# Rescheduling the layernorm, count evacuation, degree and product stages across the five engines of the hand-synchronised GNN kernel

A Trainium2 kernel in raw Bass, reviewed for correctness before it was run.

## The reference

~~~python
import numpy as np
import jax
import jax.numpy as jnp
def _softmax(x, axis=-1):
    return jax.nn.softmax(x, axis=axis)
def _gelu(x):
    return jax.nn.gelu(x, approximate=True)
def _silu(x):
    return jax.nn.silu(x)
def _sigmoid(x):
    return jax.nn.sigmoid(x)
def _layernorm(x, axis=-1, eps=1e-05):
    m = jnp.mean(x, axis=axis, keepdims=True)
    v = jnp.var(x, axis=axis, keepdims=True)
    return (x - m) / jnp.sqrt(v + eps)
def _scatter_add(tgt, idx, src, axis=0):
    return tgt.at[idx].add(src)
def _segment_sum(src, seg, n):
    return jax.ops.segment_sum(src, seg, n)
kernel_name = 'mk_gnn_preln_d1_gnn_r32_3ea862'
def setup_inputs(seed: int=0):
    np.random.seed(seed)
    _w = jnp.asarray
    def _rec_inputs():
        import jax
        import jax.numpy as jnp
        _gk = jax.random.key(seed)
        x = -0.0002928 + 1 * jax.random.normal(jax.random.fold_in(_gk, 1), (512, 256), jnp.float32)
        _s = jax.random.randint(jax.random.fold_in(_gk, 2), (8192,), 0, 512, jnp.int32)
        _d = jax.random.randint(jax.random.fold_in(_gk, 3), (8192,), 0, 512, jnp.int32)
        _loop = jnp.arange(512, dtype=jnp.int32)
        src = jnp.concatenate([_s, _d, _loop])
        dst = jnp.concatenate([_d, _s, _loop])
        _o = jnp.argsort(dst, stable=True)
        src = src[_o]
        dst = dst[_o]
        return (x, src, dst)
    x, src, dst = _rec_inputs()
    def _L0_gnn_setup():
        import jax, jax.numpy as jnp
        import numpy as np
        N_NODES = 512
        N_EDGES = 8192
        D_IN = 256
        D_OUT = 256
        key = jax.random.key(seed)
        k1, k2, k3, k4 = jax.random.split(key, 4)
        x = jax.random.normal(k1, (N_NODES, D_IN), dtype=jnp.float32)
        edge_index = jax.random.randint(k2, (2, N_EDGES), 0, N_NODES, dtype=jnp.int64)
        limit = float(np.sqrt(6.0 / (D_IN + D_OUT)))
        W = jax.random.uniform(k3, (D_OUT, D_IN), minval=-limit, maxval=limit, dtype=jnp.float32)
        B = jax.random.normal(k4, (D_OUT, D_IN), dtype=jnp.float32) * 0.02
        return {'x': x, 'edge_index': edge_index, 'W': W, 'B': B}
    _L0_gnn_all = _L0_gnn_setup()
    _L0_gnn_in = {k: v for k, v in _L0_gnn_all.items() if k in ('W', 'B')}
    del _L0_gnn_all
    return {'x': x, 'src': src, 'dst': dst, 'L0_gnn_W': _L0_gnn_in['W'], 'L0_gnn_B': _L0_gnn_in['B']}
def reference(x, src, dst, L0_gnn_W, L0_gnn_B):
    import jax
    import jax.numpy as jnp
    def _L0_gnn_ref(x, edge_index, W, B):
        import jax, jax.numpy as jnp
        import numpy as np
        N_NODES = 512
        N_EDGES = 8192
        D_IN = 256
        D_OUT = 256
        N = x.shape[0]
        src = edge_index[0]
        dst = edge_index[1]
        A = jnp.zeros((N, N), dtype=x.dtype).at[dst, src].set(1.0)
        deg = jnp.bincount(dst, length=N).astype(x.dtype)
        inv_deg = 1.0 / jnp.where(deg == 0, 1.0, deg)
        propagated = inv_deg[:, None] * (A @ x)
        return propagated @ W.T + x @ B.T
    edge_index = jnp.stack([src, dst])
    h = jnp.maximum(_layernorm(x, axis=-1), 0.0)
    x = x + _L0_gnn_ref(h, edge_index, L0_gnn_W, L0_gnn_B)
    return x
_drawn_inputs = setup_inputs
def setup_inputs(seed=0):
    import zlib
    import numpy as np
    out = dict(_drawn_inputs(seed))
    spreads = {}
    factors = {}
    for name, (base, spread) in spreads.items():
        noise = np.random.default_rng([zlib.crc32(name.encode()), seed]).standard_normal(out[name].shape)
        drawn = base * np.exp(spread * noise) if base else spread * noise
        out[name] = jnp.asarray(drawn.astype(out[name].dtype))
    for name, factor in factors.items():
        out[name] = (out[name] * factor).astype(out[name].dtype)
    return out
~~~

## The kernel before

This version passed the check below.

~~~python
import math
import concourse.bass as bass
import concourse.mybir as mybir
P = 128
N = 512
D = 256
E = 16896
KB = N // P
T = E // P
FC = D // P
COLS = P * KB
EPS = 1e-5
CHUNKS = [3, 6, 9] + [12] * 8 + [9, 6, 3]
STARTS = [sum(CHUNKS[:c]) for c in range(len(CHUNKS) + 1)]
SPREAD = 3.5
def centre(t):
    return (P * t + P / 2) * N / E
def width(c):
    at = [(t + 0.5) / T for t in range(STARTS[c], STARTS[c + 1])]
    stray = max((E - N) ** 0.5 * N / E * (s * (1 - s)) ** 0.5 for s in at)
    return 2 * math.ceil(P * N / E / 2 + 1 + SPREAD * (stray + 0.3))
WIDTHS = [width(c) for c in range(len(CHUNKS))]
LO_AT = [sum(n * w * KB for n, w in zip(CHUNKS[:c], WIDTHS)) for c in range(len(CHUNKS) + 1)]
def chunk_of(t):
    return max(c for c in range(len(CHUNKS)) if STARTS[c] <= t)
def window(t):
    w = WIDTHS[chunk_of(t)]
    return min(max(round(centre(t) - w / 2), 0), N - w), w
LAST_TILE = [max(t for t in range(T) if window(t)[0] < P * (k + 1)) for k in range(KB)]
def build(nc, edges, x, wb, out):
    fp32, bf16, i32, i16 = mybir.dt.float32, mybir.dt.bfloat16, mybir.dt.int32, mybir.dt.int16
    ALU, ACT, AX = mybir.AluOpType, mybir.ActivationFunctionType, mybir.AxisListType
    sb = lambda name, shape, dt: nc.alloc_sbuf_tensor(name, shape, dt)
    pb = lambda name: nc.alloc_psum_tensor(name, [P, COLS], fp32)
    sem = lambda name: nc.alloc_semaphore(name)
    zeros = sb("zeros", [P, COLS], bf16)
    ones = sb("ones", [P, P], fp32)
    ident = sb("ident", [P, P], fp32)
    iota = sb("iota", [P, P], i16)
    iota_all = sb("iota_all", [P, KB * COLS], i16)
    base_i = sb("base_i", [P, T], i32)
    base = sb("base", [P, T], fp32)
    half = sb("half", [P, KB], fp32)
    ed = sb("ed", [P, 2, T], i32)
    lo = sb("lo", [P, T], i16)
    hi2 = sb("hi2", [P, T, 2], i16)
    rel2 = sb("rel2", [P, T, 2], i16)
    key = sb("key", [P, T], fp32)
    off = sb("off", [P, 2, T], fp32)
    unread = sb("unread", [P, 2, T], bf16)
    n_out = sb("n_out", [P, 1], fp32)
    bad = sb("bad", [1, 1], i32)
    hi_hot = sb("hi_hot", [P, T, P], bf16)
    lo_hot = sb("lo_hot", [P, LO_AT[-1]], bf16)
    lo_full = sb("lo_full", [P, KB * COLS], bf16)
    xs = sb("xs", [P, KB, D], fp32)
    xz = sb("xz", [P, KB, D], fp32)
    wbs = sb("wbs", [P, FC, 2 * D], fp32)
    scratch = sb("scratch", [P, 2 * KB, D], bf16)
    nmean = sb("nmean", [P, KB], fp32)
    vsum = sb("vsum", [P, KB], fp32)
    var = sb("var", [P, KB], fp32)
    rstd = sb("rstd", [P, KB], fp32)
    g = sb("g", [P, KB, D], fp32)
    gT = sb("gT", [P, FC, N], fp32)
    parts = [sb(f"y{i}", [P, KB, D], fp32) for i in range(3)]
    upper = [t[:, :, :].bitcast(bf16).rearrange("p k (d h) -> p k d h", h=2)[:, :, :, 1] for t in parts]
    cnt = sb("cnt", [P, KB, COLS], fp32)
    adj = sb("adj", [P, KB, P, KB], bf16)
    pairs = sb("pairs", [P, KB, P, 2], fp32)
    dsum = sb("dsum", [P, KB, P], fp32)
    degc = sb("degc", [P, KB], fp32)
    inv = sb("inv", [P, KB], fp32)
    res = sb("res", [P, KB, D], fp32)
    bank = [pb(f"bank{k}") for k in range(KB)]
    py = [pb(f"py{j}") for j in range(2)]
    pz = [pb(f"pz{j}") for j in range(2)]
    s_x, s_e, s_w = [sem("x01_loaded"), sem("x23_loaded")], sem("edges_loaded"), sem("weights_loaded")
    s_zero, s_iota, s_ident, s_basei, s_half = (sem(n) for n in (
        "zeros_ready", "iota_ready", "ident_ready", "base_iota", "half_ready"))
    s_prep, s_rel, s_hi, s_lo = (sem(n) for n in ("dve_prep", "rel_ready", "hi_ready", "lo_ready"))
    s_off, s_nout = sem("outside_steps"), sem("n_out_ready")
    s_mean, s_g, s_sq, s_var, s_rstd = (sem(n) for n in (
        "mean_ready", "g_ready", "square_ready", "var_ready", "rstd_ready"))
    s_gt, s_gtc, s_y, s_yc, s_y1, s_y2, s_z, s_xz = (sem(n) for n in (
        "gT_in_psum", "gT_ready", "y_in_psum", "y_ready", "y_first_rest",
        "y_second_rest", "z_in_psum", "xz_ready"))
    s_counts, s_cnt, s_adj, s_dsum, s_prod, s_deg, s_inv, s_res, s_out = (sem(n) for n in (
        "counts_in_psum", "counts_ready", "adj_ready", "degree_sums", "product_in_psum",
        "degrees_clamped", "inv_ready", "result_ready", "out_written"))
    s_pair = sem("degree_pairs")
    s_bp, s_bad, s_full, s_used, s_iall = (sem(n) for n in (
        "bad_in_psum", "bad_ready", "full_window_ready", "full_window_used", "iota_all_ready"))
    xv = x.rearrange("(k p) f -> p k f", p=P)
    ov = out.rearrange("(k p) f -> p k f", p=P)
    wv = wb.rearrange("(c p) f -> p c f", p=P)
    with nc.Block() as block:
        @block.sync
        def _(sp):
            sp.dma_start(ed[:, :, :], edges).then_inc(s_e, 16)
            sp.dma_start(xs[:, 2:KB, :], xv[:, 2:KB, :]).then_inc(s_x[1], 16)
            sp.dma_start(wbs[:, :, :], wv).then_inc(s_w, 16)
            def store(k, rnd):
                sp.wait_ge(s_res, rnd * KB + k + 1)
                sp.dma_start(ov[:, k, :], res[:, k, :]).then_inc(s_out, 16)
            for k in range(KB):
                store(k, 0)
            sp.wait_ge(s_out, 16 * KB)
            sp.wait_ge(s_bad, 1)
            with sp.If(sp.value_load(bad[0:1, 0:1], min_val=0, max_val=E) > 0):
                for k in range(KB):
                    store(k, 1)
                sp.wait_ge(s_out, 32 * KB)
        @block.gpsimd
        def _(pool):
            pool.memset(zeros[:, :], 0.0).then_inc(s_zero, 1)
            pool.iota(base_i[:, :], [[P, T]], base=P // 2, channel_multiplier=0).then_inc(s_basei, 1)
            pool.iota(iota[:, :], [[1, P]], base=0, channel_multiplier=0,
                      allow_small_or_imprecise_dtypes=True).then_inc(s_iota, 1)
            pool.memset(ones[:, :], 1.0).then_inc(s_ident, 1)
            pool.memset(half[:, :], -0.5).then_inc(s_half, 1)
            pool.wait_ge(s_ident, 1)
            pool.affine_select(ident[:, :], ones[:, :], [[-1, P]], ALU.is_equal, 0.0, base=0,
                               channel_multiplier=1).then_inc(s_ident, 1)
            pool.wait_ge(s_rel, 1)
            for c in range(len(CHUNKS)):
                a, z, w = STARTS[c], STARTS[c + 1], WIDTHS[c] * KB - 1.0
                pool.tensor_scalar(off[:, 0, a:z], rel2[:, a:z, 0], w, w, ALU.max, ALU.subtract)
            pool.tensor_scalar(off[:, 1, :], rel2[:, :, 0], 0.0, -1.0, ALU.min,
                               ALU.mult).then_inc(s_off, 1)
            pool.wait_ge(s_sq, 1)
            pool.tensor_scalar(var[:, :], vsum[:, :], 1.0 / D, EPS, ALU.mult, ALU.add).then_inc(s_var, 1)
            pool.wait_ge(s_var, 1)
            pool.wait_ge(s_half, 1)
            pool.tensor_tensor(rstd[:, :], var[:, :], half[:, :], ALU.pow).then_inc(s_rstd, 1)
            def split(i, pair):
                ks = slice(2 * pair, 2 * pair + 2)
                pool.tensor_tensor(parts[i + 1][:, ks, :], parts[i][:, ks, :], upper[i][:, ks, :],
                                   ALU.subtract).then_inc((s_y1, s_y2)[i], 1)
            def degree_sum(k, rnd):
                pool.wait_ge(s_cnt, rnd * KB + k + 1)
                if rnd:
                    pool.wait_ge(s_prod, KB)
                c = cnt[:, k, :].rearrange("p (d r) -> p d r", r=KB)
                pool.tensor_tensor(pairs[:, k, :, :], c[:, :, 0:2], c[:, :, 2:4], ALU.add).then_inc(s_pair, 1)
                pool.wait_ge(s_pair, rnd * KB + k + 1)
                pool.tensor_tensor(dsum[:, k, :], pairs[:, k, :, 0], pairs[:, k, :, 1],
                                   ALU.add).then_inc(s_dsum, 1)
            degree_sum(0, 0)
            for pair in range(2):
                pool.wait_ge(s_yc, 2 * pair + 2)
                split(0, pair)
                pool.wait_ge(s_y1, pair + 1)
                split(1, pair)
            for k in range(1, KB):
                degree_sum(k, 0)
            pool.wait_ge(s_bad, 1)
            with pool.If(pool.value_load(bad[0:1, 0:1], min_val=0, max_val=E) > 0):
                pool.iota(iota_all[:, :], [[1, KB * COLS]], base=0, channel_multiplier=0,
                          allow_small_or_imprecise_dtypes=True).then_inc(s_iall, 1)
                for k in range(KB):
                    degree_sum(k, 1)
        @block.scalar
        def _(act):
            act.dma_start(xs[:, 0:2, :], xv[:, 0:2, :]).then_inc(s_x[0], 16)
            for k in range(KB):
                act.wait_ge(s_x[k // 2], 16)
                act.activation(scratch[:, k, :], xs[:, k, :], ACT.Copy, scale=-1.0 / D,
                               accum_out=nmean[:, k:k + 1]).then_inc(s_mean, 1)
            for k in range(KB):
                act.wait_ge(s_mean, k + 1)
                a = act.activation(scratch[:, KB + k, :], xs[:, k, :], ACT.Square, bias=nmean[:, k:k + 1],
                                   accum_out=vsum[:, k:k + 1])
            a.then_inc(s_sq, 1)
            for j in range(FC):
                act.wait_ge(s_gt, j + 1)
                act.activation(gT[:, j, :], py[j][:, :], ACT.Copy).then_inc(s_gtc, 1)
            def y_out(k):
                act.wait_ge(s_y, k // 2 + 1)
                act.activation(parts[0][:, k, :], py[k // 2][:, k % 2 * D:k % 2 * D + D], ACT.Copy,
                               scale=rstd[:, k:k + 1]).then_inc(s_yc, 1)
            def counts_out(k, rnd):
                if rnd:
                    act.wait_ge(s_used, T + 1)
                else:
                    act.wait_ge(s_counts, k + 1)
                act.activation(cnt[:, k, :], bank[k][:, :], ACT.Copy).then_inc(s_cnt, 1)
                if k < KB - 1 and not rnd:
                    act.activation(adj[:, k, :, :].rearrange("p d r -> p (d r)"), bank[k][:, :],
                                   ACT.Sign).then_inc(s_adj, 1)
            act.wait_ge(s_off, 1)
            act.activation(unread[:, :, :], off[:, :, :], ACT.Copy, accum_out=n_out[:, :]).then_inc(s_nout, 1)
            counts_out(0, 0)
            act.wait_ge(s_rstd, 1)
            y_out(0)
            y_out(1)
            act.wait_ge(s_bp, 1)
            act.activation(bad[0:1, 0:1], pz[0][0:1, 0:1], ACT.Copy).then_inc(s_bad, 1)
            y_out(2)
            y_out(3)
            for k in range(1, KB):
                counts_out(k, 0)
            act.wait_ge(s_bad, 1)
            with act.If(act.value_load(bad[0:1, 0:1], min_val=0, max_val=E) > 0):
                for k in range(KB):
                    counts_out(k, 1)
        @block.vector
        def _(dve):
            dve.wait_ge(s_basei, 1)
            for c in range(len(CHUNKS)):
                a, z = STARTS[c], STARTS[c + 1]
                last = dve.tensor_scalar(base_i[:, a:z], base_i[:, a:z], N / E, -WIDTHS[c] / 2.0,
                                         ALU.mult, ALU.add)
            last.then_inc(s_prep, 1)
            dve.wait_ge(s_prep, 1)
            dve.tensor_scalar(base[:, :], base_i[:, :], 0.0, float(N - WIDTHS[-1]),
                              ALU.max, ALU.min).then_inc(s_prep, 1)
            dve.wait_ge(s_prep, 2)
            dve.tensor_scalar(base[:, :], base[:, :], float(KB), None, ALU.mult).then_inc(s_prep, 1)
            dve.wait_ge(s_e, 16)
            low = ed[:, :, :].bitcast(i16).rearrange("p a (t h) -> p a t h", h=2)[:, 0, :, 0]
            dve.tensor_scalar(lo[:, :], low, P.bit_length() - 1, None,
                              ALU.logical_shift_right).then_inc(s_prep, 1)
            dve.tensor_scalar(hi2[:, :, :], low[:, :, None].to_broadcast([P, T, 2]), P - 1, None,
                              ALU.bitwise_and).then_inc(s_prep, 1)
            dve.wait_ge(s_prep, 4)
            dve.scalar_tensor_tensor(key[:, :], ed[:, 1, :], float(KB), lo[:, :],
                                     ALU.mult, ALU.add).then_inc(s_prep, 1)
            dve.wait_ge(s_iota, 1)
            def one_hot(c, out, idx, width):
                a, n, h = STARTS[c], CHUNKS[c], width // 2
                o = out.rearrange("p (t h two) -> p t h two", h=h, two=2)
                i0 = iota[:, 0:width].rearrange("p (h two) -> p h two", two=2)[:, None, :, :] \
                    .to_broadcast([P, n, h, 2])
                i1 = idx[:, a:a + n, None, :].to_broadcast([P, n, h, 2])
                return dve.tensor_tensor(o, i0, i1, ALU.is_equal)
            def hi_one_hot(c):
                one_hot(c, hi_hot[:, STARTS[c]:STARTS[c + 1], :].rearrange("p t h -> p (t h)"),
                        hi2, P).then_inc(s_hi, 1)
            def lo_one_hot(c):
                one_hot(c, lo_hot[:, LO_AT[c]:LO_AT[c + 1]], rel2, WIDTHS[c] * KB).then_inc(s_lo, 1)
            def residual(k):
                dve.wait_ge(s_rstd, 1)
                dve.wait_ge(s_z, k // 2 + 1)
                dve.scalar_tensor_tensor(xz[:, k, :], pz[k // 2][:, k % 2 * D:k % 2 * D + D],
                                         rstd[:, k:k + 1], xs[:, k, :], ALU.mult,
                                         ALU.add).then_inc(s_xz, 1)
            def adjacency(k, rnd):
                dve.wait_ge(s_cnt, rnd * KB + k + 1)
                if rnd:
                    dve.wait_ge(s_prod, KB)
                dve.tensor_scalar(adj[:, k, :, :], cnt[:, k, :].rearrange("p (d r) -> p d r", r=KB),
                                  1.0, None, ALU.min).then_inc(s_adj, 1)
            def result(k, rnd):
                n = rnd * KB + k
                dve.wait_ge(s_prod, n + 1)
                dve.tensor_scalar(degc[:, k:k + 1], bank[k][:, D:D + 1], 1.0, None,
                                  ALU.max).then_inc(s_deg, 1)
                dve.wait_ge(s_deg, n + 1)
                dve.reciprocal(inv[:, k:k + 1], degc[:, k:k + 1]).then_inc(s_inv, 1)
                dve.wait_ge(s_inv, n + 1)
                dve.wait_ge(s_xz, k + 1)
                if rnd:
                    dve.wait_ge(s_out, 16 * KB)
                dve.scalar_tensor_tensor(res[:, k, :], bank[k][:, 0:D], inv[:, k:k + 1],
                                         xz[:, k, :], ALU.mult, ALU.add).then_inc(s_res, 1)
            dve.wait_ge(s_prep, 5)
            hi_one_hot(0)
            dve.wait_ge(s_prep, 6)
            dve.tensor_tensor(rel2[:, :, :], key[:, :, None].to_broadcast([P, T, 2]),
                              base[:, :, None].to_broadcast([P, T, 2]), ALU.subtract).then_inc(s_rel, 1)
            hi_one_hot(1)
            dve.wait_ge(s_rel, 1)
            lo_one_hot(0)
            lo_one_hot(1)
            hi_one_hot(2)
            lo_one_hot(2)
            for k in range(KB):
                dve.wait_ge(s_mean, k + 1)
                dve.tensor_scalar(g[:, k, :], xs[:, k, :], nmean[:, k:k + 1], 0.0, ALU.add,
                                  ALU.max).then_inc(s_g, 1)
            for c in range(3, len(CHUNKS)):
                hi_one_hot(c)
                lo_one_hot(c)
                if c == 9:
                    residual(0)
                    residual(1)
            residual(2)
            residual(3)
            adjacency(KB - 1, 0)
            for k in range(KB):
                result(k, 0)
            with dve.If(dve.value_load(bad[0:1, 0:1], min_val=0, max_val=E) > 0):
                dve.wait_ge(s_iall, 1)
                with dve.Fori(0, T) as t:
                    dve.wait_ge(s_used, t + 1)
                    dve.tensor_scalar(lo_full[:, :], iota_all[:, :], key[:, bass.ds(t, 1)], None,
                                      ALU.is_equal).then_inc(s_full, 1)
                for k in range(KB):
                    adjacency(k, 1)
                for k in range(KB):
                    result(k, 1)
        @block.tensor
        def _(pe):
            def clear_counts():
                for k in range(KB):
                    pe.matmul(bank[k][:, :], zeros[:, 0:P], zeros[:, :], start=True, stop=False,
                              skip_group_check=True)
            def tile(t):
                c, (b, w) = chunk_of(t), window(t)
                at = LO_AT[c] + (t - STARTS[c]) * w * KB
                cut = min(w, (b // P + 1) * P - b)
                for d0, d1 in ((0, cut), (cut, w)):
                    if d0 < d1:
                        k, c0 = (b + d0) // P, (b + d0) % P * KB
                        last = pe.matmul(bank[k][:, c0:c0 + (d1 - d0) * KB], hi_hot[:, t, :],
                                         lo_hot[:, at + d0 * KB:at + d1 * KB], start=False,
                                         stop=False, skip_group_check=True)
                if t in LAST_TILE:
                    last.then_inc(s_counts, 1)
            def transposes(j):
                for k in range(KB):
                    if j == 0:
                        pe.wait_ge(s_g, k + 1)
                    m = pe.transpose(py[j][:, k * P:(k + 1) * P], g[:, k, j * P:(j + 1) * P], ident[:, :])
                m.then_inc(s_gt, 1)
            def dense(k, ps, half, done):
                for j in range(FC):
                    m = pe.matmul(ps[k // 2][:, k % 2 * D:k % 2 * D + D], gT[:, j, k * P:(k + 1) * P],
                                  wbs[:, j, half * D:half * D + D], start=(j == 0), stop=(j == FC - 1))
                if k % 2:
                    m.then_inc(done, 1)
            def sum_outside():
                pe.wait_ge(s_nout, 1)
                pe.matmul(pz[0][0:1, 0:1], n_out[:, :], ones[:, 0:1], start=True, stop=True).then_inc(s_bp, 1)
            def product(k, rnd):
                n = rnd * KB + k
                pe.wait_ge(s_adj, n + 1)
                for i in range(3):
                    for r in range(KB):
                        if r % 2 == 0:
                            pe.wait_ge((s_yc, s_y1, s_y2)[i], (r + 2, r // 2 + 1)[i > 0])
                        pe.matmul(bank[k][:, 0:D], adj[:, k, :, r], upper[i][:, r, :],
                                  start=(i == 0 and r == 0), stop=(i == 2 and r == KB - 1))
                pe.wait_ge(s_dsum, n + 1)
                pe.matmul(bank[k][:, D:D + 1], dsum[:, k, :], ones[:, 0:1], start=True,
                          stop=True).then_inc(s_prod, 1)
            def tiles(*chunks):
                for c in chunks:
                    pe.wait_ge(s_hi, c + 1)
                    pe.wait_ge(s_lo, c + 1)
                    for t in range(STARTS[c], STARTS[c + 1]):
                        tile(t)
            pe.wait_ge(s_zero, 1)
            clear_counts()
            pe.wait_ge(s_ident, 2)
            tiles(0, 1, 2)
            transposes(0)
            transposes(1)
            tiles(3)
            pe.wait_ge(s_w, 16)
            pe.wait_ge(s_gtc, 2)
            dense(0, py, 0, s_y)
            dense(1, py, 0, s_y)
            tiles(4)
            sum_outside()
            dense(2, py, 0, s_y)
            dense(3, py, 0, s_y)
            tiles(5, 6)
            pe.wait_ge(s_bad, 1)
            dense(0, pz, 1, s_z)
            dense(1, pz, 1, s_z)
            tiles(7, 8)
            product(0, 0)
            dense(2, pz, 1, s_z)
            dense(3, pz, 1, s_z)
            tiles(9, 10)
            product(1, 0)
            tiles(11, 12, 13)
            product(2, 0)
            product(3, 0)
            pe.wait_ge(s_bad, 1)
            with pe.If(pe.value_load(bad[0:1, 0:1], min_val=0, max_val=E) > 0):
                pe.wait_ge(s_res, KB)
                clear_counts()
                pe.nop().then_inc(s_used, 1)
                with pe.Fori(0, T) as t:
                    pe.wait_ge(s_full, t + 1)
                    for k in range(KB):
                        m = pe.matmul(bank[k][:, :], hi_hot[:, bass.ds(t, 1), :].rearrange("p a b -> p (a b)"),
                                      lo_full[:, k * COLS:(k + 1) * COLS], start=False,
                                      stop=False, skip_group_check=True)
                    m.then_inc(s_used, 1)
                for k in range(KB):
                    product(k, 1)
def kernel(**inputs):
    import numpy as np
    import concourse.bacc as bacc
    from concourse.bass_utils import run_bass_kernel_spmd
    x = np.ascontiguousarray(inputs["x"])
    w, b = np.asarray(inputs["L0_gnn_W"]), np.asarray(inputs["L0_gnn_B"])
    arrays = {
        "edges": np.ascontiguousarray(np.stack(
            [np.asarray(inputs[n]).reshape(T, P).T for n in ("src", "dst")], axis=1)),
        "x": x,
        "wb": np.ascontiguousarray(np.concatenate([w.T, b.T], axis=1)),
    }
    nc = bacc.Bacc("TRN2", target_bir_lowering=False, num_devices=1)
    aps = [nc.dram_tensor(n, a.shape, mybir.dt.from_np(a.dtype), kind="ExternalInput").ap()
           for n, a in arrays.items()]
    out = nc.dram_tensor("out", (N, D), mybir.dt.float32, kind="ExternalOutput").ap()
    build(nc, *aps, out)
    return run_bass_kernel_spmd(nc, [arrays], core_ids=[0]).results[0]["out"]
~~~

## The change

The change shortens the critical path of the graph layer. It interleaves squares with the transposed copies on ScalarE and takes the adjacency for all four banks straight from PSUM with Sign. Degree sums move into the idle `py` banks, so `product` itself no longer holds the wait on `s_dsum` and the reciprocals can be ready earlier. Chunks of equal width are merged into `RUNS` to save instructions, and a second round of clearing matmuls keeps TensorE busy at the start.

~~~diff
--- before.py
+++ after.py
@@ -11,16 +11,20 @@
 COLS = P * KB
 EPS = 1e-5
 CHUNKS = [3, 6, 9] + [12] * 8 + [9, 6, 3]
 STARTS = [sum(CHUNKS[:c]) for c in range(len(CHUNKS) + 1)]
+CLEARS = 2
 SPREAD = 3.5
 def centre(t):
     return (P * t + P / 2) * N / E
 def width(c):
     at = [(t + 0.5) / T for t in range(STARTS[c], STARTS[c + 1])]
     stray = max((E - N) ** 0.5 * N / E * (s * (1 - s)) ** 0.5 for s in at)
     return 2 * math.ceil(P * N / E / 2 + 1 + SPREAD * (stray + 0.3))
 WIDTHS = [width(c) for c in range(len(CHUNKS))]
+RUNS = [(STARTS[c], STARTS[e], w) for c, e, w in (
+    (c, next((e for e in range(c, len(WIDTHS)) if WIDTHS[e] != w), len(WIDTHS)), w)
+    for c, w in enumerate(WIDTHS) if c == 0 or WIDTHS[c - 1] != w)]
 LO_AT = [sum(n * w * KB for n, w in zip(CHUNKS[:c], WIDTHS)) for c in range(len(CHUNKS) + 1)]
 def chunk_of(t):
     return max(c for c in range(len(CHUNKS)) if STARTS[c] <= t)
 def window(t):
@@ -87,9 +91,9 @@
         "y_second_rest", "z_in_psum", "xz_ready"))
     s_counts, s_cnt, s_adj, s_dsum, s_prod, s_deg, s_inv, s_res, s_out = (sem(n) for n in (
         "counts_in_psum", "counts_ready", "adj_ready", "degree_sums", "product_in_psum",
         "degrees_clamped", "inv_ready", "result_ready", "out_written"))
-    s_pair = sem("degree_pairs")
+    s_pair, s_degp = sem("degree_pairs"), sem("degrees_in_psum")
     s_bp, s_bad, s_full, s_used, s_iall = (sem(n) for n in (
         "bad_in_psum", "bad_ready", "full_window_ready", "full_window_used", "iota_all_ready"))
     xv = x.rearrange("(k p) f -> p k f", p=P)
     ov = out.rearrange("(k p) f -> p k f", p=P)
@@ -122,14 +126,14 @@
             pool.wait_ge(s_ident, 1)
             pool.affine_select(ident[:, :], ones[:, :], [[-1, P]], ALU.is_equal, 0.0, base=0,
                                channel_multiplier=1).then_inc(s_ident, 1)
             pool.wait_ge(s_rel, 1)
-            for c in range(len(CHUNKS)):
-                a, z, w = STARTS[c], STARTS[c + 1], WIDTHS[c] * KB - 1.0
-                pool.tensor_scalar(off[:, 0, a:z], rel2[:, a:z, 0], w, w, ALU.max, ALU.subtract)
+            for a, z, w in RUNS:
+                pool.tensor_scalar(off[:, 0, a:z], rel2[:, a:z, 0], w * KB - 1.0, w * KB - 1.0,
+                                   ALU.max, ALU.subtract)
             pool.tensor_scalar(off[:, 1, :], rel2[:, :, 0], 0.0, -1.0, ALU.min,
                                ALU.mult).then_inc(s_off, 1)
-            pool.wait_ge(s_sq, 1)
+            pool.wait_ge(s_sq, KB)
             pool.tensor_scalar(var[:, :], vsum[:, :], 1.0 / D, EPS, ALU.mult, ALU.add).then_inc(s_var, 1)
             pool.wait_ge(s_var, 1)
             pool.wait_ge(s_half, 1)
             pool.tensor_tensor(rstd[:, :], var[:, :], half[:, :], ALU.pow).then_inc(s_rstd, 1)
@@ -166,14 +170,13 @@
             for k in range(KB):
                 act.wait_ge(s_x[k // 2], 16)
                 act.activation(scratch[:, k, :], xs[:, k, :], ACT.Copy, scale=-1.0 / D,
                                accum_out=nmean[:, k:k + 1]).then_inc(s_mean, 1)
-            for k in range(KB):
+            def squares(k):
                 act.wait_ge(s_mean, k + 1)
-                a = act.activation(scratch[:, KB + k, :], xs[:, k, :], ACT.Square, bias=nmean[:, k:k + 1],
-                                   accum_out=vsum[:, k:k + 1])
-            a.then_inc(s_sq, 1)
-            for j in range(FC):
+                act.activation(scratch[:, KB + k, :], xs[:, k, :], ACT.Square, bias=nmean[:, k:k + 1],
+                               accum_out=vsum[:, k:k + 1]).then_inc(s_sq, 1)
+            def gt_out(j):
                 act.wait_ge(s_gt, j + 1)
                 act.activation(gT[:, j, :], py[j][:, :], ACT.Copy).then_inc(s_gtc, 1)
             def y_out(k):
                 act.wait_ge(s_y, k // 2 + 1)
@@ -181,36 +184,40 @@
                                scale=rstd[:, k:k + 1]).then_inc(s_yc, 1)
             def counts_out(k, rnd):
                 if rnd:
                     act.wait_ge(s_used, T + 1)
+                    act.wait_ge(s_prod, KB)
                 else:
                     act.wait_ge(s_counts, k + 1)
+                act.activation(adj[:, k, :, :].rearrange("p d r -> p (d r)"), bank[k][:, :],
+                               ACT.Sign).then_inc(s_adj, 1)
                 act.activation(cnt[:, k, :], bank[k][:, :], ACT.Copy).then_inc(s_cnt, 1)
-                if k < KB - 1 and not rnd:
-                    act.activation(adj[:, k, :, :].rearrange("p d r -> p (d r)"), bank[k][:, :],
-                                   ACT.Sign).then_inc(s_adj, 1)
+            squares(0)
+            squares(1)
+            gt_out(0)
+            squares(2)
+            gt_out(1)
+            squares(3)
             act.wait_ge(s_off, 1)
             act.activation(unread[:, :, :], off[:, :, :], ACT.Copy, accum_out=n_out[:, :]).then_inc(s_nout, 1)
-            counts_out(0, 0)
             act.wait_ge(s_rstd, 1)
             y_out(0)
             y_out(1)
             act.wait_ge(s_bp, 1)
             act.activation(bad[0:1, 0:1], pz[0][0:1, 0:1], ACT.Copy).then_inc(s_bad, 1)
             y_out(2)
             y_out(3)
-            for k in range(1, KB):
+            for k in range(KB):
                 counts_out(k, 0)
             act.wait_ge(s_bad, 1)
             with act.If(act.value_load(bad[0:1, 0:1], min_val=0, max_val=E) > 0):
                 for k in range(KB):
                     counts_out(k, 1)
         @block.vector
         def _(dve):
             dve.wait_ge(s_basei, 1)
-            for c in range(len(CHUNKS)):
-                a, z = STARTS[c], STARTS[c + 1]
-                last = dve.tensor_scalar(base_i[:, a:z], base_i[:, a:z], N / E, -WIDTHS[c] / 2.0,
+            for a, z, w in RUNS:
+                last = dve.tensor_scalar(base_i[:, a:z], base_i[:, a:z], N / E, -w / 2.0,
                                          ALU.mult, ALU.add)
             last.then_inc(s_prep, 1)
             dve.wait_ge(s_prep, 1)
             dve.tensor_scalar(base[:, :], base_i[:, :], 0.0, float(N - WIDTHS[-1]),
@@ -244,21 +251,18 @@
                 dve.wait_ge(s_z, k // 2 + 1)
                 dve.scalar_tensor_tensor(xz[:, k, :], pz[k // 2][:, k % 2 * D:k % 2 * D + D],
                                          rstd[:, k:k + 1], xs[:, k, :], ALU.mult,
                                          ALU.add).then_inc(s_xz, 1)
-            def adjacency(k, rnd):
-                dve.wait_ge(s_cnt, rnd * KB + k + 1)
-                if rnd:
-                    dve.wait_ge(s_prod, KB)
-                dve.tensor_scalar(adj[:, k, :, :], cnt[:, k, :].rearrange("p (d r) -> p d r", r=KB),
-                                  1.0, None, ALU.min).then_inc(s_adj, 1)
+            def inverse(k, rnd):
+                n = rnd * KB + k
+                dve.wait_ge(s_degp, n + 1)
+                dve.tensor_scalar(degc[:, k:k + 1], py[k % 2][:, k:k + 1], 1.0, None,
+                                  ALU.max).then_inc(s_deg, 1)
+                dve.wait_ge(s_deg, n + 1)
+                dve.reciprocal(inv[:, k:k + 1], degc[:, k:k + 1]).then_inc(s_inv, 1)
             def result(k, rnd):
                 n = rnd * KB + k
                 dve.wait_ge(s_prod, n + 1)
-                dve.tensor_scalar(degc[:, k:k + 1], bank[k][:, D:D + 1], 1.0, None,
-                                  ALU.max).then_inc(s_deg, 1)
-                dve.wait_ge(s_deg, n + 1)
-                dve.reciprocal(inv[:, k:k + 1], degc[:, k:k + 1]).then_inc(s_inv, 1)
                 dve.wait_ge(s_inv, n + 1)
                 dve.wait_ge(s_xz, k + 1)
                 if rnd:
                     dve.wait_ge(s_out, 16 * KB)
@@ -272,34 +276,33 @@
             hi_one_hot(1)
             dve.wait_ge(s_rel, 1)
             lo_one_hot(0)
             lo_one_hot(1)
-            hi_one_hot(2)
-            lo_one_hot(2)
             for k in range(KB):
                 dve.wait_ge(s_mean, k + 1)
                 dve.tensor_scalar(g[:, k, :], xs[:, k, :], nmean[:, k:k + 1], 0.0, ALU.add,
                                   ALU.max).then_inc(s_g, 1)
-            for c in range(3, len(CHUNKS)):
+            for c in range(2, len(CHUNKS)):
                 hi_one_hot(c)
                 lo_one_hot(c)
-                if c == 9:
-                    residual(0)
-                    residual(1)
-            residual(2)
-            residual(3)
-            adjacency(KB - 1, 0)
             for k in range(KB):
-                result(k, 0)
+                residual(k)
+            inverse(0, 0)
+            result(0, 0)
+            inverse(1, 0)
+            result(1, 0)
+            inverse(2, 0)
+            inverse(3, 0)
+            result(2, 0)
+            result(3, 0)
             with dve.If(dve.value_load(bad[0:1, 0:1], min_val=0, max_val=E) > 0):
                 dve.wait_ge(s_iall, 1)
                 with dve.Fori(0, T) as t:
                     dve.wait_ge(s_used, t + 1)
                     dve.tensor_scalar(lo_full[:, :], iota_all[:, :], key[:, bass.ds(t, 1)], None,
                                       ALU.is_equal).then_inc(s_full, 1)
                 for k in range(KB):
-                    adjacency(k, 1)
-                for k in range(KB):
+                    inverse(k, 1)
                     result(k, 1)
         @block.tensor
         def _(pe):
             def clear_counts():
@@ -332,54 +335,69 @@
                     m.then_inc(done, 1)
             def sum_outside():
                 pe.wait_ge(s_nout, 1)
                 pe.matmul(pz[0][0:1, 0:1], n_out[:, :], ones[:, 0:1], start=True, stop=True).then_inc(s_bp, 1)
-            def product(k, rnd):
+            def degrees(k, rnd):
+                n = rnd * KB + k
+                pe.wait_ge(s_dsum, n + 1)
+                if n >= 2:
+                    pe.wait_ge(s_deg, n - 1)
+                pe.matmul(py[k % 2][:, k:k + 1], dsum[:, k, :], ones[:, 0:1], start=True,
+                          stop=True).then_inc(s_degp, 1)
+            def product(k, rnd, parts=range(3)):
                 n = rnd * KB + k
                 pe.wait_ge(s_adj, n + 1)
-                for i in range(3):
+                for i in parts:
                     for r in range(KB):
                         if r % 2 == 0:
                             pe.wait_ge((s_yc, s_y1, s_y2)[i], (r + 2, r // 2 + 1)[i > 0])
-                        pe.matmul(bank[k][:, 0:D], adj[:, k, :, r], upper[i][:, r, :],
-                                  start=(i == 0 and r == 0), stop=(i == 2 and r == KB - 1))
-                pe.wait_ge(s_dsum, n + 1)
-                pe.matmul(bank[k][:, D:D + 1], dsum[:, k, :], ones[:, 0:1], start=True,
-                          stop=True).then_inc(s_prod, 1)
+                        m = pe.matmul(bank[k][:, 0:D], adj[:, k, :, r], upper[i][:, r, :],
+                                      start=(i == 0 and r == 0), stop=(i == 2 and r == KB - 1))
+                if i == 2:
+                    m.then_inc(s_prod, 1)
             def tiles(*chunks):
                 for c in chunks:
                     pe.wait_ge(s_hi, c + 1)
                     pe.wait_ge(s_lo, c + 1)
                     for t in range(STARTS[c], STARTS[c + 1]):
                         tile(t)
             pe.wait_ge(s_zero, 1)
-            clear_counts()
+            for _ in range(CLEARS):
+                clear_counts()
+            tiles(0, 1)
             pe.wait_ge(s_ident, 2)
-            tiles(0, 1, 2)
             transposes(0)
             transposes(1)
-            tiles(3)
+            tiles(2)
             pe.wait_ge(s_w, 16)
             pe.wait_ge(s_gtc, 2)
             dense(0, py, 0, s_y)
             dense(1, py, 0, s_y)
+            tiles(3)
+            dense(2, py, 0, s_y)
+            dense(3, py, 0, s_y)
             tiles(4)
             sum_outside()
-            dense(2, py, 0, s_y)
-            dense(3, py, 0, s_y)
-            tiles(5, 6)
+            tiles(5)
             pe.wait_ge(s_bad, 1)
             dense(0, pz, 1, s_z)
             dense(1, pz, 1, s_z)
+            tiles(6)
+            dense(2, pz, 1, s_z)
+            dense(3, pz, 1, s_z)
             tiles(7, 8)
             product(0, 0)
-            dense(2, pz, 1, s_z)
-            dense(3, pz, 1, s_z)
-            tiles(9, 10)
+            tiles(9)
+            degrees(0, 0)
             product(1, 0)
+            tiles(10)
+            degrees(1, 0)
             tiles(11, 12, 13)
             product(2, 0)
-            product(3, 0)
+            degrees(2, 0)
+            product(3, 0, range(2))
+            degrees(3, 0)
+            product(3, 0, range(2, 3))
             pe.wait_ge(s_bad, 1)
             with pe.If(pe.value_load(bad[0:1, 0:1], min_val=0, max_val=E) > 0):
                 pe.wait_ge(s_res, KB)
                 clear_counts()
@@ -392,8 +410,9 @@
                                       stop=False, skip_group_check=True)
                     m.then_inc(s_used, 1)
                 for k in range(KB):
                     product(k, 1)
+                    degrees(k, 1)
 def kernel(**inputs):
     import numpy as np
     import concourse.bacc as bacc
     from concourse.bass_utils import run_bass_kernel_spmd
~~~

## The check

The check is the build for the chip, then a run in the instruction-level simulator with its race detector on. The run must end, and the outputs must be finite and agree with the reference within bounds. The ways it can end:

A. it passes
B. a data race: two accesses to the same memory (SBUF, PSUM or DRAM) that nothing orders, a PSUM bank conflict among them
C. a semaphore race: a wait that different increments can meet, or an increment or clear that is not ordered with a wait and can change what the wait sees
D. deadlock or hang: instructions wait on each other for ever, whether the build finds the cycle, the simulator stops, or the run times out
E. NaN or inf turns up in an output or on the way
F. wrong values: finite, but they differ from the reference by more than the check allows
G. a read of memory that was never written or still holds another tile's data, or an access out of bounds
H. the build refuses the kernel: no space, an operand or instruction that the hardware rules do not allow, or a check of the builder such as low-precision accumulation
I. the chip stops the program with an error

## The review, before the run

**Least trusted place: `bank[k]` between `counts_out` and `product`.**
- ScalarE reads `bank[k]` twice. The old order was the `cnt` copy (`s_cnt`), then Sign (`s_adj`). For k = 3, VectorE built the adjacency after waiting on `s_cnt`. Either way, seeing `s_adj` meant both ScalarE reads had ended (for k = 3 the `cnt` copy was the only one).
- The new order is `act.activation(adj[...], bank[k][:, :], ACT.Sign).then_inc(s_adj, 1)`, then `act.activation(cnt[:, k, :], bank[k][:, :], ACT.Copy).then_inc(s_cnt, 1)`. Now `s_adj` fires with one read of the bank still to come.
- `product` opens with `pe.wait_ge(s_adj, n + 1)` and writes `bank[k][:, 0:D]` with `start=True`. It has no wait on `s_cnt`.

Indirect edges do not close the gap.
- k = 0: before its first matmul, PE has only `s_adj >= 1`, `s_yc >= 2`, `s_bad`, the one-hot semaphores and older ones. All the `y_out` calls precede `counts_out(0, 0)` on ScalarE. `s_y1` does imply `s_cnt >= 1`, because GpSimd runs `degree_sum(0, 0)` before the splits. It is awaited only at i = 1, after four matmuls have written the bank.
- k = 1: PE has also seen `s_dsum >= 1`, which covers only `cnt[0]`.
- k = 2: `degrees(1, 0)` gives `s_dsum >= 2`, which covers only `cnt[1]`.
- k = 3: `degrees(2, 0)` gives `s_dsum >= 3`. `degrees(3, 0)` waits for the fourth sum, but only after `product(3, 0, range(2))` has written the bank.

So in every trip a TensorE write and a ScalarE read of the same bank and partitions are unordered. The old `s_dsum` wait sat after the product, so it never guarded this; the instruction order did. The Trainium skill's PSUM page treats such simultaneous access as a collision the hardware does not arbitrate.

Likely timing hides some of it. `LAST_TILE` is about 35, 68, 101 and 131, so banks 0 to 2 are probably copied well before their product. Bank 3 has only `product(2, 0)` and `degrees(2, 0)` in between. A detector that follows ordering should report it regardless.

**Checked and found safe**
- `py` reuse: `degrees(0, 0)` follows `product(0, 0)`, which saw `s_yc >= 4`, so all four `y_out` reads are over.
- `py` between degrees: k and k+2 share a bank. `pe.wait_ge(s_deg, n - 1)` means inverse n-2 has read its column; this also holds for n = 4 to 7.
- `inverse` waits `s_degp >= n + 1`; `result` waits `s_prod`, `s_inv` and `s_xz`.
- `s_prod`: one increment per product. The split `product(3, 0)` increments only in its i = 2 part, and `degrees(3, 0)` between the parts uses another bank.
- `s_sq`: four increments against `wait_ge(s_sq, KB)`.
- ScalarE interleaving: `gt_out(0)` needs transposes, which need `s_g`, `s_ident` and one-hots 0 and 1. None of these needs squares.
- No cycle: `bad` needs `sum_outside`, which needs `s_nout`, issued before `y_out`. `degree_sum(0, 0)` needs `counts_out(0)`, now later, but nothing ahead of that on ScalarE needs the splits.
- `pz`: `s_bad` precedes `dense(0, pz, ...)`. Residuals wait `s_z`, and before the rerun branch PE waits on no residual except through `s_deg`.
- VectorE's load of `bad` is ordered through `s_z` and `s_prod`, both after PE's `s_bad` wait.
- `RUNS` covers 0 to 132 without gaps, with the same widths.
- The second `clear_counts` repeats a zero write on one engine.
- Numerics: Sign of a nonnegative integer equals the old min with 1.
- Rerun branch: `s_prod >= KB` now guards `adj` before Sign. The same bank ordering fault recurs there.

Chances: A 8%, B 85%, C 1%, D 2%, E 0.5%, F 1.5%, G 0.5%, H 1%, I 0.5%.

Forecast: B

## The result

The version failed with a data race.

~~~text
PsumBankConflict: PSUM bank conflict (core 0): PE WRITE(bank0) and the earlier Activation READ(bank0) both use PSUM bank 0, partitions 0-31, and nothing orders them: the earlier instruction is Activation instruction #19 and engine PE is only synchronized with Activation instructions through #18. Two engines may not access one 2048-byte PSUM bank within the same 32-partition quadrant at the same time, reads included and whether or not their bytes overlap (here partitions 0-127 on Activation and 0-127 on PE): the bank is one single-ported RAM per partition and the hardware does not arbitrate. On trn2 the NEFF runs to completion and NRT reports TRAINIUM_NC_ERROR_TYPE_PSUM_COLLISION (NRT_EXEC_COMPLETED_WITH_ERR, code 1004), a colliding read can return corrupted data and a colliding Activation or DVE write is mostly dropped; measured for every pairing of a PE write, an Activation read or write and a DVE read or write in one block, clean across quadrants and across banks. Order the two with a semaphore wait, or put them on different banks. (neuron-cc's scheduler fences such pairs, in a pass concourse does not run; Tile serializes the accesses to each PSUM bank.)
Prior Instruction I-207 : ACT Activation out=[dt.float32@cnt_set:[[2048, 128], [1, 512]]] in=[dt.float32@bank0_set:[[512, 128], [1, 512]], 0, 1, 0] func=ActivationFunctionType.Copy  update:S[counts_ready]++1
Current Instruction I-583 :  PE Matmult wait:S[y_ready]>=2 out=[dt.float32@bank0_set:[[512, 128], [1, 256]]] in=[dt.bfloat16@y0_set+1:[[2048, 128], [2, 256]], dt.bfloat16@adj_set:[[2048, 128], [4, 128]]] start_tensor_calc=True stop_tensor_calc=False tile_size=(128, 128) tile_position=(0, 0) 
~~~

## The repair

A later version passed the same check. Against the failing version:

~~~diff
--- before.py
+++ after.py
@@ -346,6 +346,7 @@
             def product(k, rnd, parts=range(3)):
                 n = rnd * KB + k
                 pe.wait_ge(s_adj, n + 1)
+                pe.wait_ge(s_cnt, n + 1)
                 for i in parts:
                     for r in range(KB):
                         if r % 2 == 0:
~~~

## Why

**The fault.** `counts_out` reads `bank[k]` twice, and the change swapped those two reads. It now issues `act.activation(adj[:, k, :, :].rearrange("p d r -> p (d r)"), bank[k][:, :], ACT.Sign).then_inc(s_adj, 1)` first, and `act.activation(cnt[:, k, :], bank[k][:, :], ACT.Copy).then_inc(s_cnt, 1)` after it. `product` is unchanged at its start: it waits with `pe.wait_ge(s_adj, n + 1)` and then overwrites `bank[k][:, 0:D]` with a `start=True` matmul. When `s_adj` rises, the Copy read of the bank can still be pending.

The old order was safe by position. The Copy came first and Sign second, so `s_adj` from Sign covered both reads. For k = 3 the adjacency came from VectorE, after `dve.wait_ge(s_cnt, rnd * KB + k + 1)`, so that `s_adj` also covered the Copy. The wait on `s_adj` was doing a second job that no line stated.

**How the message comes about.** The prior instruction writes `cnt` from `bank0` with `Copy` and updates `counts_ready`. That is the Copy of `counts_out(0, ...)`. The current instruction is a PE matmul into 256 columns of `bank0`, with `start_tensor_calc=True`, operands `adj` and `y0_set+1`, and a wait on `y_ready>=2`. That is i = 0, r = 0 of a product with k = 0.

Counting ScalarE's instructions in code order with the DMA as number 1 gives:
- numbers 2 to 5: the four means;
- numbers 6 to 11: `squares(0)`, `squares(1)`, `gt_out(0)`, `squares(2)`, `gt_out(1)`, `squares(3)`;
- number 12: `unread`;
- numbers 13 and 14: `y_out(0)` and `y_out(1)`;
- number 15: `bad`;
- numbers 16 and 17: `y_out(2)` and `y_out(3)`;
- number 18: Sign, and number 19: Copy, of `counts_out(0, 0)`.

The numbering rule is not printed, but this count matches the message: PE is synchronised through #18 and the conflict is with #19. The pair therefore belongs to `product(0, 0)`.

No other edge helps in time. In the old code `counts_out(0, 0)` stood before the `y_out` calls on ScalarE, so PE's wait for `s_yc >= 2` would have covered its Copy in either order of the two reads. The change moved it behind all four `y_out` calls, so the conflict on bank 0 needed that move as well as the swap. `s_y1` would imply `s_cnt >= 1`, because GpSimd runs `degree_sum(0, 0)` before its splits. PE waits for it only at i = 1, after four matmuls into the bank.

**The repair.** The one added line, `pe.wait_ge(s_cnt, n + 1)`, makes each product wait for the Copy of its own bank. `s_cnt` gets one increment per `counts_out`, in order of k, so n + 1 is reached only when Copy k of that round is done. It adds no cycle: the Copy follows Sign on ScalarE with nothing to wait for in between. This is a real ordering and not a silenced check. It gives back the head start over the Copy that issuing Sign first gave the product.

The added second clear, the merged `RUNS`, the `py` degree sums, the split `product(3, 0, ...)` and the residual order remain in the passing version and have nothing to do with the fault.

**Not settled.** The message shows only bank 0. By the code, `product(1, 0)`, `product(2, 0)` and `product(3, 0)` lacked the edge too: PE had seen `s_dsum` only for the bank before. Whether the checker would have reported them, or the rerun branch, is not run. Nor do the runs show whether the data enters the rerun branch.

## On a chip

Yes, if the two accesses overlap in time: the Trainium skill's PSUM page says a TensorE write and a ScalarE read of one bank and quadrant are not arbitrated, raise the collision error (status 1004), and can corrupt the read. By the code, a Copy that runs late would also read product values in place of counts and so spoil the degrees. How often the two overlap on a chip is not shown.

## The review in hindsight

The review was right, in letter and in cause. The step that decided it was comparing what `s_adj` proved before and after: "seeing `s_adj` meant both ScalarE reads had ended", against "`s_adj` fires with one read of the bank still to come".

It then followed the indirect edges trip by trip and found that `s_y1` implies `s_cnt >= 1` but is awaited "only at i = 1, after four matmuls have written the bank". That is the pair the tool reports: the first matmul of `product(0, 0)` against the Copy.

It also set timing aside correctly. It judged that banks 0 to 2 are "probably copied well before their product", yet expected a report regardless, and the report came on bank 0. Its statement that the fault is present "in every trip" rests on the code; the run confirms only bank 0.

## What to carry to other kernels

When two reads of one PSUM bank on an engine are reordered, check which of them carries the semaphore that releases the next writer. An increment on the earlier instruction says nothing of the later one, so the writer must be ordered, directly or through another wait, after each other engine's last access to the same bank and quadrant and not merely after the data it consumes. When an instruction is moved along its engine's queue, check also which later semaphores used to imply it. An indirect edge counts only if it is awaited before the first write. Where a consumer's data wait has also been guarding buffer reuse, check when the order changes that every other reader is still waited for before the first write.
